# A change to a kernel

A Trainium2 kernel in raw Bass. Each change is traced through the code before it is run; then its result is given, and at the end why.

## The inputs

From the reference program:

~~~python
kernel_name = 'mk_conv_seq_d4_conv_nchw512_24daa1'
~~~

The reference program's inputs, by name, type and shape:

~~~text
x: float32 [2, 512, 32, 32]
L0_conv_bn1_g: float32 [512]
L0_conv_bn1_b: float32 [512]
L0_conv_bn2_g: float32 [512]
L0_conv_bn2_b: float32 [512]
L0_conv_qw: float32 [8, 64, 64]
L0_conv_kw: float32 [8, 64, 64]
L0_conv_vw: float32 [8, 64, 64]
L0_conv_out_w: float32 [512, 512]
L0_conv_out_b: float32 [512]
L0_conv_off_dw_w: float32 [64, 1, 6, 6]
L0_conv_off_dw_b: float32 [64]
L0_conv_off_pw_w: float32 [2, 64]
L0_conv_cpb_w1: float32 [2, 128]
L0_conv_cpb_b1: float32 [128]
L0_conv_cpb_w2: float32 [128, 128]
L0_conv_cpb_b2: float32 [128]
L0_conv_cpb_w3: float32 [128, 1]
L0_conv_cpb_b3: float32 [1]
L0_conv_mlp_w1: float32 [2048, 512]
L0_conv_mlp_b1: float32 [2048]
L0_conv_mlp_w2: float32 [512, 2048]
L0_conv_mlp_b2: float32 [512]
L1_conv_dw_w: float32 [256, 1, 3, 3]
L1_conv_dw_b: float32 [256]
L1_conv_pw_w: float32 [512, 256, 1, 1]
L1_conv_pw_b: float32 [512]
L1_conv_off_w: float32 [18, 512, 3, 3]
L1_conv_off_b: float32 [18]
L1_conv_dc_w: float32 [512, 512, 3, 3]
L1_conv_dc_b: float32 [512]
L1_conv_ln_g: float32 [512]
L1_conv_ln_b: float32 [512]
L1_conv_a_dw_w: float32 [256, 1, 3, 3]
L1_conv_a_dw_b: float32 [256]
L1_conv_a_pw_w: float32 [512, 256, 1, 1]
L1_conv_a_pw_b: float32 [512]
L2_conv_wq: float32 [64, 512]
L2_conv_bq: float32 [64]
L2_conv_wk: float32 [64, 512]
L2_conv_bk: float32 [64]
L2_conv_wv: float32 [512, 512]
L2_conv_bv: float32 [512]
L2_conv_gamma: float32 [1]
L3_conv_gn_scale: float32 [512]
L3_conv_gn_bias: float32 [512]
L3_conv_W_qkv: float32 [512, 1536]
L3_conv_b_qkv: float32 [1536]
L3_conv_W_out: float32 [512, 512]
L3_conv_b_out: float32 [512]
~~~

## The kernel

This version passes the check below. Parts that the changes do not touch are left out, as marked.

~~~python
from contextlib import ExitStack
import math
import numpy as np
import concourse.bass as bass
from concourse import mybir
F32 = mybir.dt.float32
F32R = mybir.dt.float32r
BF16 = mybir.dt.bfloat16
I32 = mybir.dt.int32
U32 = mybir.dt.uint32
ALU = mybir.AluOpType
ACT = mybir.ActivationFunctionType
AX = mybir.AxisListType
P = 128
B, C, H, W = 2, 512, 32, 32
HW = H * W
TOK = B * HW
CT = C // P
NF = 512
NT = TOK // NF
GROUPS, DH = 8, 64
# ... lines 22 to 28 left out
    def sb(self, name, shape, dt=F32, side=None):
        return self.stack.enter_context(self.nc.sbuf_tensor(f"{self.tag}_{name}", shape, dt, side=side))
    def ps(self, name, shape):
        return self.stack.enter_context(self.nc.psum_tensor(f"{self.tag}_{name}", shape, F32))
    def sem(self, name):
        sem = self.stack.enter_context(self.nc.semaphore(f"{self.tag}_{name}"))
        self.used.append(sem)
        return sem
# ... lines 37 to 45 left out
def layer0_sampling(nc, d, g):
    with ExitStack() as stack:
# ... lines 48 to 50 left out
        V = g["V"]
        XN = g["X"]
# ... lines 53 to 64 left out
        XNT = s.sb("xnt", [P, PAIRS, HW // P, P])
# ... lines 66 to 68 left out
        SM = XN[:].rearrange("p t n -> p (t n)").rearrange("p (c k) -> p c k", c=HW // P)
# ... lines 70 to 74 left out
        zeroed, s1_ready, xn_ready = s.sem("zeroed"), s.sem("s1_ready"), s.sem("xn_ready")
# ... lines 76 to 97 left out
        def _(sp):
# ... lines 99 to 103 left out
            sp.wait_ge(zeroed, 1)
            for gh in range(2):
                rows = slice(gh * DH, gh * DH + DH)
# ... lines 107 to 113 left out
        def _(pool):
            pool.memset(QW[:], 0.0)
            pool.memset(KW[:], 0.0).then_inc(zeroed, 1)
            pool.memset(QP[:], 0.0).then_inc(zeroed, 1)
            pool.memset(KBD[:], 0.0)
            pool.memset(VBD[:], 0.0)
            pool.memset(PWB[:], 0.0).then_inc(zeroed, 1)
            pool.wait_ge(hx_ready, 1)
            for c in range(HW // P):
# ... lines 123 to 125 left out
        def _(pe):
# ... lines 127 to 136 left out
            for i in range(PAIRS * 2):
# ... lines 138 to 141 left out
                for k in range(4):
                    col = b * HW + (half * 4 + k) * P
# ... lines 144 to 153 left out
            pe.wait_ge(sm_ready, HW // P)
            for pr in range(PAIRS):
                for gh in range(2):
                    for c in range(HW // P):
                        mm = pe.matmul(pk[gh * DH:(gh + 1) * DH, pr, :],
                                       XNT[:, pr, c, gh * DH:(gh + 1) * DH],
                                       SM[:, c, (pr * 2 + gh) * NJ:(pr * 2 + gh + 1) * NJ],
                                       start=(c == 0), stop=(c == HW // P - 1))
# ... lines 162 to 167 left out
            for pr in range(PAIRS):
                for gh in range(2):
                    r = slice(gh * DH, gh * DH + DH)
# ... lines 171 to 174 left out
        def _(act):
# ... lines 176 to 195 left out
            act.activation(HX[:], HX[:], ACT.Relu, bias=1.0, scale=-1.0).then_inc(hx_ready, 1)
            for c in range(HW // P):
# ... lines 198 to 207 left out
                act.activation(HYA[:, c % 2, :], HYA[:, c % 2, :], ACT.Relu, bias=1.0, scale=-1.0
                               ).then_inc(hy_ready, 1)
        @block.vector
        def _(v):
# ... lines 212 to 218 left out
            v.wait_ge(zeroed, 3)
            for xy in range(2):
                for gh in range(2):
                    r = slice(gh * DH, gh * DH + DH)
                    v.tensor_copy(PWB[r, xy, gh, :], V("off_pw_w", xy)[r].broadcast_to([DH, P])).then_inc(pwb_ready, 1)
# ... lines 224 to 265 left out
            for xy in range(2):
                th = TH[:, xy].rearrange("p a g j -> p (a g) j")
                v.scalar_tensor_tensor(VG[:, xy, :].rearrange("p (a j) -> p a j", j=NJ), th, 4.0,
                                       jg[:, xy, :].unsqueeze(1).broadcast_to([P, 2 * PAIRS, NJ]),
# ... lines 270 to 279 left out
            for xy in range(2):
                r = slice(xy * DH, xy * DH + DH)
                v.tensor_tensor(NTM[r], VG[r, xy, :].rearrange("p (g e) -> p g e", e=8),
                                vec[r, V.at["j_mask"]:V.at["j_mask"] + 8].unsqueeze(1).broadcast_to([DH, P, 8]),
                                ALU.mult).then_inc(pos_step, 1)
            v.wait_ge(pos_step, 2)
            for xy in range(2):
                r = slice(xy * DH, xy * DH + DH)
                v.tensor_reduce(NTB[r, :], NTM[r], AX.X, ALU.add).then_inc(pos_step, 1)
            v.wait_ge(pos_step, 4)
            gq = vec[:, V.at["grid_q"]:V.at["grid_q"] + 32]
            v.tensor_tensor(U[0], gq.unsqueeze(1).broadcast_to([P, P, 32]),
                            NTB[:].unsqueeze(2).broadcast_to([P, P, 32]), ALU.subtract).then_inc(pos_step, 1)
# ... lines 293 to 312 left out
            for gh in range(2):
                r = slice(gh * DH, gh * DH + DH)
# ... lines 315 to 317 left out
            for gh in range(2):
                r = slice(gh * DH, gh * DH + DH)
# ... lines 320 to 322 left out
def layer0_bias(nc, d, g):
    with ExitStack() as stack:
# ... lines 325 to 332 left out
        EXP = s.sb("exp", [P, 2, HW], BF16)
        PARTS = s.sb("parts", [P, 2, 3, 2, W])
        W1X = s.sb("w1x", [P, 3, 2, P], BF16)
        SUM = s.sb("sum", [P, 4, NF])
# ... lines 337 to 361 left out
        XY = (slice(0, DH), slice(DH, P))
        FREE = 4
        ON_ACT = [t for t in range(TPI) if t % 8 in (0, 2, 3, 4, 6, 7)]
        def by_act(i, t):
            return i * len(ON_ACT) + FREE + sum(u <= t for u in ON_ACT) - sum(u - TPI > t for u in ON_ACT)
        def by_vector(i, t):
            return i * (TPI - len(ON_ACT)) + FREE + sum(u <= t for u in range(TPI) if u not in ON_ACT) \
                - sum(u - TPI > t for u in range(TPI) if u not in ON_ACT)
        def products(t):
            return t // TPI * FPI + sum(u <= t % TPI for u in range(TPI) if u not in ADDED)
# ... lines 372 to 375 left out
        def spread(eng, group, slot, axis, done):
            src = POS[XY[axis], group, :]
            eng.tensor_copy(EXP[XY[axis], slot].rearrange("p (y x) -> p y x", x=W),
                            (src if axis == 0 else src.rearrange("p o y -> p y o")).broadcast_to([DH, H, W])).then_inc(done, 1)
# ... lines 380 to 383 left out
        def _(sp):
# ... lines 385 to 395 left out
            store(slice(ITERS, ITERS + 1))
# ... lines 397 to 399 left out
        def _(pool):
# ... lines 401 to 407 left out
            def add(i, half, k, first=False):
# ... lines 409 to 415 left out
                elif not first:
                    pool.wait_ge(r2_ready, i * TPI + ADDED[n - 4] + 1 - TPI)
                pool.tensor_tensor(SUM[:, n % 4, :].rearrange("p (y x) -> p y x", x=W),
                                   PARTS[:, slot, key, 0:1, :].broadcast_to([P, H // 2, W]),
                                   PARTS[:, slot, key, 1:2, queries * (H // 2):(queries + 1) * (H // 2)]
                                   .rearrange("p o y -> p y o").broadcast_to([P, H // 2, W]), ALU.add).then_inc(sum_ready, 1)
# ... lines 422 to 428 left out
            spread(pool, slice(1, 2), 1, 0, exp_ready)
            add(0, 0, 2, True)
            spread_y(0, slice(1, 2), 1, 3)
# ... lines 432 to 450 left out
            spread(pool, slice(0, 1), 0, 0, exp_ready)
            add(ITERS - 1, 1, 1)
            spread_y(ITERS, slice(0, 1), 0, ITERS * API - LAST + 2)
# ... lines 454 to 456 left out
        def _(pe):
# ... lines 458 to 487 left out
            for slot in range(2):
                layer1_parts(slice(slot, slot + 1), slot)
# ... lines 490 to 495 left out
            with pe.Fori(0, ITERS) as i:
                nxt = (i + 1) % ITERS
                for t in range(TPI):
# ... lines 499 to 511 left out
                    k, bank = t % 4, t % 3
# ... lines 513 to 518 left out
                    pe.matmul(z2[:, bank, :], W2A[:], R1[:, k, :], start=True, stop=False)
                    pe.matmul(z2[:, bank, :], W2B[:], R1[:, k, :], start=False, stop=False)
                    pe.wait_ge(r2_ready, i * TPI + t + 1)
                    pe.matmul(z2[:, bank, :], W2A[:], R2[:, k, :], start=False, stop=True).then_inc(z2_ready, 1)
# ... lines 523 to 558 left out
        def _(v):
# ... lines 560 to 570 left out
            for axis in range(2):
                spread(v, slice(0, 1), 0, axis, first_exp)
# ... lines 573 to 597 left out
def layer0_attention(nc, d, g):
    with ExitStack() as stack:
        s = Scope(nc, stack, "att")
        Q, KBD, VBD, AO, ident = g["Q"], g["KBD"], g["VBD"], g["AO"], g["ident"]
        NC = HW // P
        qf, af = Q[:].rearrange("p t n -> p (t n)"), AO[:].rearrange("p t n -> p (t n)")
        BS = s.sb("bs", [P, 3, HW])
        E = s.sb("e", [P, 3, NC * 2, NJ])
        AT = s.sb("at", [P, 2, HW])
        MX, SU = s.sb("mx", [P, 2, NC * 2]), s.sb("su", [P, 2, NC * 2])
        ps = s.ps("ps", [P, 2, NC, P])
        pa = s.ps("pa", [P, NC, P])
# ... lines 610 to 613 left out
        at_mm, at_ready, pv_mm, out_ready = s.sem("at_mm"), s.sem("at_ready"), s.sem("pv_mm"), s.sem("out_ready")
# ... lines 615 to 624 left out
        def _(pe):
            def products(a):
# ... lines 627 to 629 left out
                for c in range(NC):
                    pe.matmul(ps[:, a % 2, c, :], qf[:, a * HW + c * P:a * HW + (c + 1) * P], KBD[:, a, :],
# ... lines 632 to 634 left out
            def turn(a):
# ... lines 636 to 638 left out
                for c in range(NC):
                    mm = pe.transpose(pa[:, c, :], E[:, a % 3, 2 * c:2 * c + 2, :].rearrange("p h j -> p (h j)"), ident[:])
                    if c % 4 == 3:
                        mm.then_inc(at_mm, 1)
            def values(a):
                for n in range(2):
                    pe.wait_ge(at_ready, 2 * a + n + 1)
                    if a:
                        pe.wait_ge(out_ready, 2 * a - 1 + n)
# ... lines 648 to 659 left out
        def _(v):
            def shift(a):
# ... lines 662 to 664 left out
                v.tensor_reduce(MX[:, u, :], sim, AX.X, ALU.max).then_inc(maxed, 1)
# ... lines 666 to 668 left out
                v.tensor_tensor(E[:, a % 3], sim, MX[:, u, :].unsqueeze(2).broadcast_to([P, NC * 2, NJ]), ALU.subtract
                                ).then_inc(shifted, 1)
            def divide(a):
                u = a % 2
                v.wait_ge(exp_done, a + 1)
                v.tensor_reduce(SU[:, u, :], E[:, a % 3], AX.X, ALU.add).then_inc(summed, 1)
                v.wait_ge(summed, a + 1)
                v.reciprocal(SU[:, u, :], SU[:, u, :]).then_inc(inverted, 1)
                v.wait_ge(inverted, a + 1)
                v.tensor_tensor(E[:, a % 3], E[:, a % 3], SU[:, u, :].unsqueeze(2).broadcast_to([P, NC * 2, NJ]), ALU.mult
                                ).then_inc(e_ready, 1)
            shift(0)
            shift(1)
            for a in range(PAIRS):
                divide(a)
# ... lines 684 to 686 left out
        def _(act):
# ... lines 688 to 690 left out
            def outputs(a):
                for n in range(2):
                    act.wait_ge(pv_mm, 2 * a + n + 1)
                    act.copy(af[:, a * HW + n * NF:a * HW + (n + 1) * NF], pv[:, n, :]).then_inc(out_ready, 1)
            exponentials(0)
            for a in range(PAIRS):
                if a + 1 < PAIRS:
                    exponentials(a + 1)
                for n in range(2):
# ... lines 700 to 702 left out
                    act.copy(AT[:, a % 2, n * NF:(n + 1) * NF], pa[:, 4 * n:4 * n + 4, :].rearrange("p c i -> p (c i)")
# ... lines 704 to 707 left out
def layer0_mlp(nc, d, g):
    with ExitStack() as stack:
        s = Scope(nc, stack, "mlp")
        X, AO, WO, W1, W2, V = g["X"], g["AO"], g["WO"], g["W1"], g["W2"], g["V"]
# ... lines 712 to 720 left out
        py = s.ps("py", [P, CT, NF])
# ... lines 722 to 740 left out
        def _(pe):
            def three(out, i, cols, xa, xb, first, last):
                a, b = WA[:, i % RING, cols], WB[:, i % RING, cols]
                pe.matmul(out, a, xa, start=first, stop=False)
# ... lines 745 to 749 left out
            with pe.Fori(0, NT) as n:
# ... lines 751 to 753 left out
                def second(m):
# ... lines 755 to 758 left out
                    for o in range(CT):
                        if m == 0:
                            pe.wait_ge(y_ready, n * CT + o + 1)
                        mm = three(py[:, o, :], i, slice(o * P, (o + 1) * P), HA[:, m % 2, :], HB[:, m % 2, :],
                                   m == 0, m == HT - 1)
                    mm.then_inc(h_free, 1)
                for m in range(CT):
                    pe.wait_ge(hid_ready, n * HT + m + 1)
                    for k in range(CT):
# ... lines 768 to 771 left out
                        mm = three(ph[:, m, :], k, slice(m * P, (m + 1) * P), AA[:, k, :], AB[:, k, :], k == 0, k == CT - 1)
                    mm.then_inc(proj_mm, 1)
                for m in range(HT):
# ... lines 775 to 780 left out
                    for k in range(CT):
# ... lines 782 to 784 left out
                        mm = three(ph[:, m % 4, :], i, slice(k * P, (k + 1) * P), XA[:, k, :], XB[:, k, :],
# ... lines 786 to 834 left out
        def _(v):
# ... lines 836 to 839 left out
            with v.Fori(0, NT) as n:
# ... lines 841 to 848 left out
                for m in range(CT):
                    v.wait_ge(proj_mm, n * CT + m + 1 + CT)
                    v.scalar_tensor_tensor(X[:, m, col], ph[:, m, :], V("out_b", m), X[:, m, col], ALU.add, ALU.add
# ... lines 852 to 855 left out
                    v.tensor_scalar(FULL[:, m % 2, :], X[:, m, col], s2[:, m:m + 1], V("bn2_b", m), ALU.mult, ALU.add
# ... lines 857 to 868 left out
                for m in range(CT):
                    v.scalar_tensor_tensor(X[:, m, col], py[:, m, :], V("mlp_b2", m), X[:, m, col], ALU.add, ALU.add
                                           ).then_inc(y_ready, 1)
def layer1_front(nc, d, g):
    with ExitStack() as stack:
        s = Scope(nc, stack, "cf")
        X, D, IDX, WT, GATE, V, ident = g["X"], g["D"], g["IDX"], g["WT"], g["GATE"], g["V"], g["ident"]
# ... lines 876 to 879 left out
        S = NT * TAPS * 4
# ... lines 881 to 883 left out
        PW = s.sb("pw", [P, K2, C])
# ... lines 885 to 893 left out
        A = {n: s.sb(n, [P, S]) for n in ("py", "px", "fy", "fx", "gy", "gx")}
# ... lines 895 to 898 left out
        junk = s.sb("junk", [P, HW])
# ... lines 900 to 904 left out
        w_in, zeroed, xp_ready, dw_step = s.sem("w_in"), s.sem("zeroed"), s.sem("xp_ready"), s.sem("dw_step")
# ... lines 906 to 910 left out
        at, pooled, pool_dw, gate_mm, ga_ready, gsum, gate = (s.sem("at"), s.sem("pooled"), s.sem("pool_dw"),
                                                              s.sem("gate_mm"), s.sem("ga_ready"), s.sem("gsum"),
                                                              s.sem("gate"))
# ... lines 914 to 922 left out
        def _(sp):
            sp.dma_start(PW[:], d["pw_wT"].rearrange("(k p) o -> p k o", p=P)).then_inc(w_in, 16)
            sp.dma_start(APW[:], d["a_pw_wT"].rearrange("(k p) o -> p k o", p=P)).then_inc(w_in, 16)
            sp.dma_start(GRID[:], d["sample_grid"]).then_inc(grid_in, 16)
            sp.wait_ge(zeroed, 3)
# ... lines 928 to 942 left out
        def _(pool):
            pool.memset(XP[:], 0.0).then_inc(zeroed, 1)
            pool.memset(DP[:], 0.0).then_inc(zeroed, 1)
            pool.memset(OFW[:], 0.0).then_inc(zeroed, 1)
            for b in range(B):
                for m in range(CT):
                    pool.wait_ge(d_ready, b * CT + m + 1)
                    pool.tensor_copy(D[:, m, b * HW:(b + 1) * HW].rearrange("p (h w) -> p h w", h=H),
                                     DP[:, m, b, 2:2 + H, 2:2 + W]).then_inc(kept, 1)
        @block.tensor
        def _(pe):
            pe.wait_ge(w_in, 16 * (2 + CT))
            for n in range(NT):
                pe.wait_ge(dw_step, TAPS * K2 * (n // 2 + 1))
                for m in range(CT):
                    if n:
                        pe.wait_ge(d_raw, (n - 1) * CT + m + 1)
                    for k in range(K2):
                        mm = pe.matmul(pp[:, m, :], PW[:, k, m * P:(m + 1) * P], DW[:, k, n * NF:(n + 1) * NF],
# ... lines 962 to 992 left out
        def _(act):
            act.wait_ge(zeroed, 1)
            for b, t in HALVES:
                act.copy(XP[:, t * B + b, 1:H + 1, 1:W + 1], X[:, t, b * HW:(b + 1) * HW].rearrange("p (h w) -> p h w", h=H)
                         ).then_inc(xp_ready, 1)
            for k in range(K2):
                for b in range(B):
                    act.activation(junk[:], X[:, K2 + k, b * HW:(b + 1) * HW], ACT.Copy, scale=1.0 / HW,
                                   accum_out=POOLED[:, k, b, 1:2]).then_inc(pooled, 1)
                    act.wait_ge(pooled, k * B + b + 1)
            act.wait_ge(zeroed, 3)
# ... lines 1004 to 1027 left out
        def _(v):
            for i, (b, t) in enumerate(HALVES):
                v.wait_ge(xp_ready, i + 1)
                o = DW[:, t, b * HW:(b + 1) * HW].rearrange("p (h w) -> p h w", h=H)
# ... lines 1032 to 1039 left out
            for k in range(K2):
                for b in range(B):
                    v.tensor_reduce(POOLED[:, k, b, 0:1], X[:, K2 + k, b * HW:(b + 1) * HW], AX.X, ALU.max).then_inc(at, 1)
# ... lines 1043 to 1057 left out
            v.reciprocal(RS[:], RS[:]).then_inc(rstd, 1)
# ... lines 1059 to 1110 left out
def layer1_deform(nc, d, g):
    with ExitStack() as stack:
        s = Scope(nc, stack, "dc")
        X, D, IDX, WT, GATE, V, ident, DCW = (g["X"], g["D"], g["IDX"], g["WT"], g["GATE"], g["V"], g["ident"], g["DCW"])
# ... lines 1115 to 1117 left out
        IS = s.sb("is", [P, SPN], U32)
# ... lines 1119 to 1123 left out
        ONE = s.sb("one", [P, P])
# ... lines 1125 to 1145 left out
        def _(pool):
            pool.memset(ONE[:], 1.0 / C).then_inc(ones_ready, 1)
            def gather(n, k, first):
                if not (first and k < RING):
# ... lines 1150 to 1167 left out
        def _(v):
# ... lines 1169 to 1179 left out
            def norm(n, step):
# ... lines 1181 to 1184 left out
                if step == 3:
                    v.wait_ge(std, n + 1)
                    v.reciprocal(MR, MR).then_inc(rstd, 1)
# ... lines 1188 to 1190 left out
                if step == 4:
# ... lines 1192 to 1194 left out
                    for m in range(CT):
                        o = X[:, m, bass.ds(n * NF, NF)]
# ... lines 1197 to 1208 left out
        def _(pe):
# ... lines 1210 to 1226 left out
            def norm(n, step):
                if step == 0:
                    pe.wait_ge(dc_ready, n * CT + 2 * CT)
                    for m in range(CT):
                        mm = pe.matmul(pm[:, 0, :], ONE[:], DC[:, m, :], start=(m == 0), stop=(m == CT - 1))
                    mm.then_inc(mean_mm, 1)
                if step == 1:
                    for m in range(CT):
                        pe.wait_ge(squared, n * CT + m + 1)
                        pe.matmul(pm[:, 1, :], ONE[:], SQ[:, m % 2, :], start=(m == 0), stop=(m == CT - 1)).then_inc(var_mm, 1)
# ... lines 1237 to 1261 left out
        def _(act):
# ... lines 1263 to 1273 left out
            def norm(n, step):
# ... lines 1275 to 1283 left out
                if step == 3:
                    for m in range(CT):
                        act.wait_ge(normed, n * CT + m + 1)
                        act.activation(DC[:, m, :], DC[:, m, :], ACT.Sigmoid, bias=V("ln_b", m), scale=V("ln_g", m)
# ... lines 1288 to 1301 left out
def layer2(nc, d, g):
    with ExitStack() as stack:
        s = Scope(nc, stack, "lin")
        X, V, ident = g["X"], g["V"], g["ident"]
        D, NC = DH, HW // P
# ... lines 1307 to 1322 left out
        ONE = s.sb("one", [P, 1])
        pq, pk = s.ps("pq", [D, NF]), s.ps("pk", [P, NC, D])
        px, pa = s.ps("px", [P, 2, C]), s.ps("pa", [P, 2, NF])
        pkx, pks = s.ps("pkx", [D, C]), s.ps("pks", [D, NF])
        w_in, one, q_mm, q_raw, k_mm, k_raw = (s.sem("w_in"), s.sem("one"), s.sem("q_mm"), s.sem("q_raw"),
# ... lines 1328 to 1347 left out
        def _(pe):
            def queries(n):
                if n:
                    pe.wait_ge(q_raw, n)
                for k in range(CT):
                    mm = pe.matmul(pq[:], WQ[:, k, :], X[:, k, n * NF:(n + 1) * NF], start=(k == 0), stop=(k == CT - 1))
                mm.then_inc(q_mm, 1)
            def keys(b):
                if b:
                    pe.wait_ge(k_raw, b)
                for c in range(NC):
                    at = b * HW + c * P
                    for k in range(CT):
                        mm = pe.matmul(pk[:, c, :], X[:, k, at:at + P], WK[:, k, :], start=(k == 0), stop=(k == CT - 1))
                mm.then_inc(k_mm, 1)
            def pixels(b):
                for c in range(NC):
# ... lines 1365 to 1367 left out
                    for k in range(CT):
                        mm = pe.transpose(px[:, i % 2, k * P:(k + 1) * P], X[:, k, b * HW + c * P:b * HW + (c + 1) * P],
                                          ident[:])
                    mm.then_inc(xt_mm, 1)
            def key_products(b):
# ... lines 1373 to 1380 left out
                for c in range(NC):
                    mm = pe.matmul(pks[:, 0:1], KR[:, b, c, :], ONE[:], start=(c == 0), stop=(c == NC - 1))
# ... lines 1383 to 1392 left out
            def outputs(b):
# ... lines 1394 to 1400 left out
                for n in range(2 * b, 2 * b + 2):
                    pe.wait_ge(qn_ready, n + 1)
                    for m in range(CT):
# ... lines 1404 to 1406 left out
                        pe.matmul(pa[:, i % 2, :], KV[:, b, m * P:(m + 1) * P], QN[:, n, :], start=True, stop=True
                                  ).then_inc(at_mm, 1)
            pe.wait_ge(w_in, 80)
            pe.wait_ge(one, 1)
            for b in range(B):
                keys(b)
# ... lines 1413 to 1422 left out
        def _(pool):
            pool.memset(ONE[:], 1.0).then_inc(one, 1)
# ... lines 1425 to 1428 left out
        def _(act):
            def keys(b):
                act.wait_ge(k_low, b + 1)
                act.activation(KM[:, b], KM[:, b], ACT.Exp, scale=PARAM).then_inc(k_exp, 1)
# ... lines 1433 to 1435 left out
            def query_exp(n):
                act.wait_ge(q_low, n + 1)
                act.activation(QM[:, n, :], QM[:, n, :], ACT.Exp, scale=PARAM).then_inc(q_exp, 1)
            act.wait_ge(w_in, 80)
            for b in range(B):
                keys(b)
# ... lines 1442 to 1454 left out
        def _(v):
            def outputs(b):
                for n in range(2 * b, 2 * b + 2):
                    v.wait_ge(n_mm, n + 1)
                    v.reciprocal(RN[:, n, :], norms[n % 2]).then_inc(rn_ready, 1)
# ... lines 1460 to 1462 left out
                for n in range(2 * b, 2 * b + 2):
                    for m in range(CT):
                        o = X[:, m, n * NF:(n + 1) * NF]
                        v.wait_ge(at_mm, n * CT + m + 1)
                        v.scalar_tensor_tensor(o, pa[:, (n * CT + m) % 2, :], V("gamma"), o, ALU.mult, ALU.add
                                               ).then_inc(x_ready, 1)
            v.wait_ge(w_in, 80)
            for b in range(B):
                v.wait_ge(k_mm, b + 1)
                v.tensor_tensor(KT[:, b], pk[:], BK[:].unsqueeze(1).broadcast_to([P, NC, D]), ALU.add).then_inc(k_raw, 1)
# ... lines 1473 to 1493 left out
                v.tensor_scalar(KSB[:, b, :], KS[:, b:b + 1].broadcast_to([D, D]), 1e-10, None, ALU.add).then_inc(ksb_ready, 1)
# ... lines 1495 to 1501 left out
def layer3_front(nc, d, g):
    with ExitStack() as stack:
        s = Scope(nc, stack, "gn")
        X, V = g["X"], g["V"]
        qk_parts, v_heads = g["qk_parts"], g["v_heads"]
        NC, HEADS, RING = HW // P, C // DH, 4
# ... lines 1508 to 1526 left out
        def _(sp):
            sp.dma_start(g["x_dram"], X[:].rearrange("p t n -> p (t n)")).then_inc(x_out, 16)
# ... lines 1529 to 1567 left out
                    for k in range(CT):
                        mm = pe.matmul(pq[:, m % RING, :], WQK[:, k, m * P:(m + 1) * P], HN[:, k, bass.ds(n * NF, NF)],
                                       start=(k == 0), stop=(k == CT - 1))
                    mm.then_inc(qk_mm, 1)
        @block.scalar
        def _(act):
            act.wait_ge(step, 4)
            act.activation(RS[:], DV[:], ACT.Sqrt, bias=V("eps6")).then_inc(std, 1)
            act.wait_ge(step, 8)
            for b in range(B):
                for m in range(2, CT):
                    act.activation(HN[:, m, b * HW:(b + 1) * HW], X[:, m, b * HW:(b + 1) * HW], ACT.Identity,
                                   bias=SH[:, m, b:b + 1], scale=RS[:, m, b:b + 1]).then_inc(hn_a, 1)
            with act.Fori(0, NT) as n:
                for m in range(2 * CT):
                    act.wait_ge(qk_mm, n * 2 * CT + m + 1)
                    act.wait_ge(part_out[m % RING], n * 32 * PER + 32 * (m // RING) + 16)
                    act.activation(R1[:, m % RING, :], pq[:, m % RING, :], ACT.Identity, bias=V("b_qk", m)).then_inc(r1_ready, 1)
        @block.vector
        def _(v):
            for m in range(CT):
                for n in range(NT):
                    v.bn_stats(ST[:, m, n, :], X[:, m, n * NF:(n + 1) * NF]).then_inc(stats, 1)
            v.wait_ge(stats, CT * NT)
            for m in range(CT):
                for b in range(B):
                    v.bn_aggr(MV[:, m, b, :], ST[:, m, b * 2:b * 2 + 2, :].rearrange("p a q -> p (a q)")).then_inc(mv_ready, 1)
            v.wait_ge(avg_mm, 1)
            v.tensor_copy(GM[:], pg[:, 0, 0:CT * B * 2].rearrange("p (m b q) -> p m b q", m=CT, b=B)).then_inc(step, 1)
            v.wait_ge(step, 1)
            v.tensor_tensor(DV[:], MV[:, :, :, 0], GM[:, :, :, 0], ALU.subtract).then_inc(step, 1)
            v.wait_ge(step, 2)
            v.tensor_tensor(DV[:], DV[:], DV[:], ALU.mult).then_inc(step, 1)
            v.wait_ge(avg_mm, 2)
            v.tensor_tensor(DV[:], pg[:, 1, 0:CT * B].rearrange("p (m b) -> p m b", m=CT), GM[:, :, :, 1], ALU.add
                            ).then_inc(step, 1)
            v.wait_ge(std, 1)
            v.reciprocal(RS[:], RS[:]).then_inc(step, 1)
            v.wait_ge(step, 5)
            v.tensor_tensor(RS[:], RS[:], V("gn_scale", 0, CT).unsqueeze(2).broadcast_to([P, CT, B]), ALU.mult).then_inc(step, 1)
            v.wait_ge(step, 6)
            v.tensor_tensor(SH[:], GM[:, :, :, 0], RS[:], ALU.mult).then_inc(step, 1)
            v.wait_ge(step, 7)
            v.tensor_tensor(SH[:], V("gn_bias", 0, CT).unsqueeze(2).broadcast_to([P, CT, B]), SH[:], ALU.subtract).then_inc(step, 1)
            v.wait_ge(step, 8)
            for b in range(B):
                for m in range(2):
                    v.tensor_scalar(HN[:, m, b * HW:(b + 1) * HW], X[:, m, b * HW:(b + 1) * HW], RS[:, m, b:b + 1],
                                    SH[:, m, b:b + 1], ALU.mult, ALU.add).then_inc(hn_v, 1)
            v.sem_inc(r2_ready, RING)
            for i in range(CHUNKS):
                v.wait_ge(v_mm, i + 1)
                if i >= RING:
                    v.wait_ge(v_out[i % RING], 16 * (i // RING))
                v.tensor_tensor(VE[:, i % RING, :], pv[:, i % 2, :], BV[:], ALU.add).then_inc(v_ready, 1)
            with v.Fori(0, NT) as n:
                for m in range(2 * CT):
                    v.wait_ge(r1_ready, n * 2 * CT + m + 1)
                    v.scalar_tensor_tensor(R2[:, m % RING, :], pq[:, m % RING, :], V("b_qk", m),
                                           R1[:, m % RING, :].bitcast(F32), ALU.add, ALU.subtract).then_inc(r2_ready, 1)
def layer3_attention(nc, d, g):
    with ExitStack() as stack:
        s = Scope(nc, stack, "sa")
        AO, ident = g["AO"], g["ident"]
        qk_parts, v_heads = g["qk_parts"], g["v_heads"]
        af = AO[:].rearrange("p t n -> p (t n)")
        NC = HW // P
        STEPS = 2 * NC
        UNITS = 2 * NC
        SLOTS = 3
        GS = CT * B
        ADDS = 2 * (NC - 1)
        QA = s.sb("qa", [P, SLOTS, 2, HW], F32R)
        KA = s.sb("ka", [P, SLOTS, 2, HW], F32R)
        KB = s.sb("kb", [DH + 2, SLOTS, 2, HW], F32R)
        QB = s.sb("qb", [DH + 2, SLOTS, 2, HW], F32R)
        VS = s.sb("vs", [P, 2, 2, NC, DH])
        ET = g["X"][:].rearrange("p t (k u n) -> p (t k) u n", u=2, n=NF)
        ACC = s.sb("acc", [P, 2, 2, NF])
        MX = s.sb("mx", [P, UNITS])
# ... lines 1648 to 1659 stand in the diff
        loaded = [s.sem(f"loaded{j}") for j in range(SLOTS)]
# ... lines 1661 to 1674 stand in the diff
                t, b = divmod(pair, B)
                j = pair % SLOTS
                q = [qk_parts[t, b, part].rearrange("(u e) n -> e u n", e=DH) for part in range(2)]
                k = [qk_parts[CT + t, b, part].rearrange("(u e) n -> e u n", e=DH) for part in range(2)]
                sp.dma_start(QA[0:DH, j].bitcast(F32), q[0]).then_inc(loaded[j], 16)
                sp.dma_start(KA[0:DH, j].bitcast(F32), k[0]).then_inc(loaded[j], 16)
                sp.dma_start(QA[DH:P, j].bitcast(F32), q[1]).then_inc(loaded[j], 16)
# ... lines 1682 to 1687 stand in the diff
                    sp.dma_start(VS[:, pair % 2, u], v_heads[b, t * 2 + u]).then_inc(values_in[pair % 2], 16)
            def maxima(pair):
                sp.wait_ge(mt_done, pair + 1)
                for u in range(2):
                    for part in range(2):
                        row, src = DH + part, (part * 2 + u) * NC
                        sp.dma_start(QB[row:row + 1, pair % SLOTS, u, :].bitcast(F32).rearrange("a (j n) -> a j n", n=P),
                                     MT[src:src + NC, pair % 2, :].bitcast(F32)).then_inc(m_in[pair % 2], 16)
            load(0)
            load_values(0)
# ... lines 1698 to 1703 stand in the diff
                if pair and pair + 2 < GS:
                    sp.wait_ge(b_mm, pair * 2 * STEPS)
                    load(pair + 2)
                if pair and pair + 1 < GS:
                    sp.wait_ge(pv_mm, 2 * pair)
                    load_values(pair + 1)
                if pair + 1 < GS:
                    maxima(pair + 1)
# ... lines 1712 to 1717 stand in the diff
                    h = pair * 2 + half
                    for k in range(1, NC):
                        for u in range(2):
                            acc = ACC[:, half, u, :]
                            pool.wait_ge(exp_done, (h * NC + k) * 2 + u + 1)
                            if k > 1:
                                pool.wait_ge(added, h * ADDS + (k - 2) * 2 + u + 1)
                            elif h >= 2:
                                pool.wait_ge(sum_mm, (h - 2) * 2 + u + 1)
                            pool.tensor_tensor(acc, ET[:, 0, u, :] if k == 1 else acc, ET[:, k, u, :], ALU.add
                                               ).then_inc(added, 1)
        @block.tensor
        def _(pe):
# ... lines 1731 to 1743 stand in the diff
                    pe.wait_ge(mt_done, pair)
                pe.transpose(pt[:, 0:P], MM[:].rearrange("p a j -> p (a j)").bitcast(F32), ident[:]).then_inc(m_mm, 1)
            def second_pass(pair, u, c):
                half, k = divmod(c, NC)
                j, keys, cols = pair % SLOTS, slice(k * P, (k + 1) * P), slice(half * NF, (half + 1) * NF)
                i = (pair * STEPS + c) * 2 + u
                if i >= 2:
                    pe.wait_ge(exp_done, i - 1)
                pe.matmul(pb[:, u, :], KA[:, j, u, keys], QA[:, j, u, cols], start=True, stop=False)
                pe.matmul(pb[:, u, :], KB[:, j, u, keys], QB[:, j, u, cols], start=False, stop=True).then_inc(b_mm, 1)
            def values(pair, c):
                half, k = divmod(c, NC)
                if k == 0 and pair:
                    pe.wait_ge(out_ready, (pair - 1) * 2 + half + 1)
                for u in range(2):
                    pe.wait_ge(exp_done, (pair * STEPS + c) * 2 + u + 1)
                    mm = pe.matmul(po[u * DH:(u + 1) * DH, half, :], VS[:, pair % 2, u, k, :], ET[:, k, u, :],
                                   start=(k == 0), stop=(k == NC - 1))
                if k == NC - 1:
                    mm.then_inc(pv_mm, 1)
            def sums(pair, half):
# ... lines 1765 to 1778 stand in the diff
            for pair in range(GS):
# ... lines 1780 to 1805 stand in the diff
        def _(act):
            def copy_maxima(pair):
                act.wait_ge(m_mm, pair + 1)
                if pair >= 2:
                    act.wait_ge(m_in[pair % 2], pair // 2 * 64)
                act.copy(MT[:, pair % 2, :], pt[:, 0:P]).then_inc(mt_done, 1)
            copy_maxima(0)
            for pair in range(GS):
                for c in range(STEPS):
                    half, k = divmod(c, NC)
                    h = pair * 2 + half
                    for u in range(2):
                        act.wait_ge(b_mm, (pair * STEPS + c) * 2 + u + 1)
                        if h:
                            act.wait_ge(added, (h - 1) * ADDS + (max(k, 1) - 1) * 2 + u + 1)
                        act.activation(ET[:, k, u, :], pb[:, u, :], ACT.Exp, scale=DH ** -0.5).then_inc(exp_done, 1)
                    if c == TURN and pair + 1 < GS:
                        copy_maxima(pair + 1)
# ... lines 1824 to 1863 stand in the diff
                            if AT_STEP[n] == c:
# ... lines 1865 to 1875 stand in the diff
        X, AO, V = g["X"], g["AO"], g["V"]
        WO = g["W_OUT"]
        py = s.ps("py", [P, 2 * CT, NF])
        y_mm, x_ready, stored = s.sem("y_mm"), s.sem("x_ready"), s.sem("stored")
        x_in = s.sem("x_in")
        block = s.block()
        BANKS = 2 * CT
        @block.sync
        def _(sp):
            sp.dma_start(X[:].rearrange("p t n -> p (t n)"), g["x_dram"]).then_inc(x_in, 16)
            for n in range(NT):
                b, half = divmod(n, 2)
                for m in range(CT):
                    sp.wait_ge(x_ready, n * CT + m + 1)
                    sp.dma_start(out.rearrange("b (t p) h w -> t p b (h w)", p=P)[m, :, b, half * NF:(half + 1) * NF],
                                 X[:, m, n * NF:(n + 1) * NF]).then_inc(stored, 16)
            sp.wait_ge(stored, 16 * NT * CT)
        @block.tensor
        def _(pe):
            for n in range(NT):
                for m in range(CT):
                    i = n * CT + m
                    if i >= BANKS:
                        pe.wait_ge(x_ready, i - BANKS + 1)
                    for k in range(CT):
                        mm = pe.matmul(py[:, i % BANKS, :], WO[:, k, m * P:(m + 1) * P], AO[:, k, n * NF:(n + 1) * NF],
                                       start=(k == 0), stop=(k == CT - 1))
                    mm.then_inc(y_mm, 1)
        @block.vector
        def _(v):
            v.wait_ge(x_in, 16)
            for n in range(NT):
                for m in range(CT):
                    i = n * CT + m
                    o = X[:, m, n * NF:(n + 1) * NF]
                    v.wait_ge(y_mm, i + 1)
                    v.scalar_tensor_tensor(o, py[:, i % BANKS, :], V("b_out", m), o, ALU.add, ALU.add).then_inc(x_ready, 1)
class Columns:
    def __init__(self):
        self.at, self.n, self.tile = {}, 0, None
    def add(self, name, width):
        self.at[name] = self.n
        self.n += width
    def __call__(self, name, col=0, n=1):
        return self.tile[:, self.at[name] + col:self.at[name] + col + n]
WEIGHT_COLUMNS = [("bn1_g", 4), ("bn1_b", 4), ("bn2_g", 4), ("bn2_b", 4), ("out_b", 4), ("mlp_b1", 16), ("mlp_b2", 4),
                  ("off_dw_b", 1), ("off_dw_w", 36), ("off_pw_w", 2), ("cpb_b2", 1), ("cpb_w3", 1), ("cpb_b3", 1),
                  ("pw_b", 4), ("off_b", 1), ("dw_w", 18), ("dw_b", 2), ("a_dw_w", 18), ("a_dw_b", 2), ("a_pw_b", 4),
                  ("dc_b", 4), ("ln_g", 4), ("ln_b", 4), ("bq", 1), ("gamma", 1),
                  ("gn_scale", 4), ("gn_bias", 4), ("b_qk", 8), ("b_out", 4)]
SHAPE_COLUMNS = [("neg_px", 1), ("neg_py", 8), ("w_part", 3), ("u_part", 3), ("u_one", 1), ("j_mask", 8),
                 ("grid_q", 32), ("j_grid", 128),
                 ("eps5", 1), ("eps6", 1)]
def columns():
    c = Columns()
    for name, width in WEIGHT_COLUMNS + SHAPE_COLUMNS:
        c.add(name, width)
    return c
def shape_columns():
    f = np.float32
    p = np.arange(P)
    axis, j8, term = p // 64, (p // 8) % 8, p % 8
    u_of = np.array([0, 1, 2, 0, 1, 0, 9, 9])
    w_of = np.array([0, 0, 0, 1, 1, 2, 0, 1])
    up, wp = u_of[term], w_of[term]
    one = ((term >= 6) & ~((axis == 1) & (term == 7))).astype(f)
    wp = np.where((axis == 1) & (term == 6), 2, wp)
    cols = [(-(p % W)).astype(f)[:, None],
            np.stack([-(4 * c + p // W) for c in range(8)], 1).astype(f),
            np.stack([wp == k for k in range(3)], 1).astype(f),
            np.stack([up == k for k in range(3)], 1).astype(f),
            one[:, None],
            np.stack([j8 == k for k in range(8)], 1).astype(f),
            np.broadcast_to(f(2.0) * np.arange(32, dtype=f) / f(31) - f(1.0), (P, 32)),
            np.broadcast_to(np.concatenate([np.arange(64) % 8, np.arange(64) // 8]).astype(f), (P, 128)),
            np.full((P, 1), 1e-5, f), np.full((P, 1), 1e-6, f)]
    return np.concatenate(cols, axis=1).astype(f)
def sample_grid():
    n, tap, q = (a.reshape(1, -1) for a in np.meshgrid(np.arange(NT), np.arange(9), np.arange(4), indexing="ij"))
    p = np.arange(P)[:, None]
    return np.stack([(n % 2) * (NF // W) + q * (P // W) + p // W + tap // 3 - 1, p % W + tap % 3 - 1 + 0 * n,
                     (n // 2) * (H + 4) * (W + 4) + 2 * (W + 4) + 2 + 0 * p], axis=1).astype(np.float32)
def lay_out(inputs):
    i = {k.replace("_conv", ""): np.asarray(v) for k, v in inputs.items()}
    col = lambda a: a.reshape(-1, P).T
    both = lambda a: np.concatenate([a, a], axis=0)
    taps = lambda a: a.reshape(-1, P, 9).transpose(1, 0, 2).reshape(P, -1)
    qkv = lambda a: a.reshape(-1, C // DH, 3, DH).transpose(0, 2, 1, 3).reshape(-1, 3 * C).squeeze()
    every = lambda a: np.broadcast_to(a.reshape(1, -1), (P, a.size))
# ... lines 1965 to 1990 left out
def build(nc, d, out):
    Scope.used.clear()
    with ExitStack() as stack:
# ... lines 1994 to 1997 left out
        g["X"] = s.sb("x", [P, CT, TOK])
        with ExitStack() as l0:
            a = Scope(nc, l0, "l0")
            SPARE = 16
            g["bias_dram"] = nc.dram_tensor("bias_dram", (SPARE + GROUPS * B * NJ, HW), F32).ap()
# ... lines 2003 to 2012 left out
            def prefetch(sp):
                for t in range(CT):
                    sp.dma_start(g["X"][:, t, :].rearrange("p (b n) -> p b n", b=B),
# ... lines 2016 to 2034 left out
        with ExitStack() as l3:
# ... lines 2036 to 2050 left out
            g["qk_parts"] = nc.dram_tensor("qk_parts", (2 * CT, B, 2, P, HW), F32).ap()
            g["x_dram"] = nc.dram_tensor("layer3_input", (P, CT * TOK), F32).ap()
            g["v_heads"] = nc.dram_tensor("v_heads", (B, C // DH, P, HW // P, DH), F32).ap()
# ... lines 2054 to 2073 left out
~~~

## The check

Each version is built for the chip and then run in the instruction-level simulator with its race detector on. The run must end, and the outputs must be finite and agree with the reference within bounds. A version can fail by a data race, a semaphore race, a deadlock, NaN or inf, wrong values, a read of memory that it has not written, or a refusal by the build. The simulator fills memory that was never written with NaN and refuses most reads of bytes that still belong to an earlier tile. The race detector takes semaphore waits and drains, with what follows from them, as order. Queue order serves between TensorE's matmuls and transposes, except in the row-tile case below; on another engine it does not order a compute instruction's write after an earlier compute instruction's read, whatever the distance. It also counts as data races, when nothing orders them, two engines on one PSUM bank and 32-partition quadrant, reads included; two matmuls from different row tiles of one tiling mode into one bank and quadrant; and two Pool instructions in which different Q7 cores both read or both write the same 16 partitions, the cores being counted from each operand's start partition. A wait on an engine's compute instruction covers its earlier compute instructions. Most reads of SBUF or PSUM bytes last written under another tensor's name are refused, padding included.

## Change 1, to the kernel above

~~~diff
--- before.py
+++ after.py
@@ -1648,12 +1648,14 @@
         MM = s.sb("mm", [P, 2, UNITS], F32R)
         MT = s.sb("mt", [2 * UNITS, 2, P], F32R)
         RC = s.sb("rc", [P, NF])
-        ONE, NEG = s.sb("one", [P, DH]), s.sb("neg", [P, 1])
+        ONE, ZERO = s.sb("one", [P, DH]), s.sb("zero", [2, HW])
+        MXP = s.sb("mxp", [P, UNITS, 2])
         pa, pb = s.ps("pa", [P, 2, NF]), s.ps("pb", [P, 2, NF])
         po = s.ps("po", [P, 2, NF])
         pt, psm = s.ps("pt", [2 * UNITS, NF]), s.ps("psm", [P, NF])
-        ones_set, neg_set, rows_set, zeroed = s.sem("ones_set"), s.sem("neg_set"), s.sem("rows_set"), s.sem("zeroed")
+        ones_set, rows_set, zeroed = s.sem("ones_set"), s.sem("rows_set"), s.sem("zeroed")
         a_mm, max_done, m_step, m_mm, mt_done = (s.sem(n) for n in ("a_mm", "max_done", "m_step", "m_mm", "mt_done"))
+        m_joined = s.sem("m_joined")
         b_mm, exp_done, pv_mm, added, sum_mm, rec_done, out_ready = (
             s.sem(n) for n in ("b_mm", "exp_done", "pv_mm", "added", "sum_mm", "rec_done", "out_ready"))
         wo_in = s.sem("wo_in")
@@ -1661,14 +1663,19 @@
         values_in = [s.sem(f"values_in{b}") for b in range(2)]
         m_in = [s.sem(f"maxima_in{b}") for b in range(2)]
         block = s.block()
-        AT_STEP = [0, 1, 2, 2, 3, 4, 5, 6, 6, 7, 8, 9, 10, 11, 12, 13]
-        TURN = 14
+        AT_STEP = [0, 1, 2, 2, 3, 4, 5, 6, 6, 7, 8, 9, 9, 10, 11, 12]
+        TURN = 13
+        SUMS_1, SUMS_0 = 3, 10
+        PIECES = 4
+        PW = NF // PIECES
         def bank(pair, n):
             return (pa, pb)[n % 2] if pair == 0 else pa
-        def row_bank_uses(pair, n):
+        def maxima_taken(pair, n, half):
             if pair == 0:
                 return max(0, n - 1)
-            return pair * UNITS + n
+            return max(UNITS, UNITS + ((pair - 1) * UNITS + n) * 2 - 1 + half)
+        def loads(pair):
+            return sum(6 if p < SLOTS else 7 for p in range(pair % SLOTS, pair + 1, SLOTS))
         @block.sync
         def _(sp):
             def load(pair):
@@ -1682,6 +1689,9 @@
                 sp.dma_start(KA[DH:P, j].bitcast(F32), k[0]).then_inc(loaded[j], 16)
                 sp.dma_start(KB[0:DH, j].bitcast(F32), k[1]).then_inc(loaded[j], 16)
                 sp.dma_start(QB[0:DH, j].bitcast(F32), q[0]).then_inc(loaded[j], 16)
+                if pair >= SLOTS:
+                    sp.dma_start(QB[DH:DH + 2, j].bitcast(F32), ZERO[:].unsqueeze(1).broadcast_to([2, 2, HW])
+                                 ).then_inc(loaded[j], 16)
             def load_values(pair):
                 t, b = divmod(pair, B)
                 for u in range(2):
@@ -1698,6 +1708,7 @@
             load(1)
             load_values(1)
             load(2)
+            sp.wait_ge(zeroed, SLOTS + 1)
             sp.dma_start(g["W_OUT"][:], d["w_out"].rearrange("(k p) m -> p k m", p=P)).then_inc(wo_in, 16)
             maxima(0)
             for pair in range(GS):
@@ -1712,6 +1723,13 @@
             sp.wait_ge(wo_in, 16)
         @block.gpsimd
         def _(pool):
+            for j in range(SLOTS):
+                pool.memset(KB[DH:DH + 2, j].rearrange("p u n -> p (u n)").bitcast(F32), -1.0).then_inc(rows_set, 1)
+                pool.memset(QB[DH:DH + 2, j].rearrange("p u n -> p (u n)").bitcast(F32), 0.0).then_inc(zeroed, 1)
+            pool.wait_ge(rows_set, SLOTS)
+            pool.wait_ge(zeroed, SLOTS)
+            pool.memset(ZERO[:], 0.0).then_inc(zeroed, 1)
+            pool.wait_ge(zeroed, SLOTS + 1)
             pool.memset(ONE[:], 1.0).then_inc(ones_set, 1)
             for pair in range(GS):
                 for half in range(2):
@@ -1731,13 +1749,13 @@
             def first_pass(pair, n):
                 u, c = divmod(n, NC)
                 j, cols, out = pair % SLOTS, slice(c * P, (c + 1) * P), bank(pair, n)
-                if row_bank_uses(pair, n):
-                    pe.wait_ge(max_done, row_bank_uses(pair, n))
                 for half in range(2):
+                    if maxima_taken(pair, n, half):
+                        pe.wait_ge(max_done, maxima_taken(pair, n, half))
                     keys = slice(half * NF, (half + 1) * NF)
                     pe.matmul(out[:, half, :], QA[:, j, u, cols], KA[:, j, u, keys], start=True, stop=False)
-                    mm = pe.matmul(out[:, half, :], QB[:, j, u, cols], KB[:, j, u, keys], start=False, stop=True)
-                mm.then_inc(a_mm, 1)
+                    pe.matmul(out[:, half, :], QB[:, j, u, cols], KB[:, j, u, keys], start=False, stop=True
+                              ).then_inc(a_mm, 1)
             def turn_maxima(pair):
                 pe.wait_ge(m_step, (pair + 1) * 2)
                 if pair:
@@ -1765,14 +1783,14 @@
                 h = pair * 2 + half
                 pe.wait_ge(added, (h + 1) * ADDS)
                 if h:
-                    pe.wait_ge(rec_done, h)
+                    pe.wait_ge(rec_done, h * PIECES)
                 for u in range(2):
                     pe.matmul(psm[u * DH:(u + 1) * DH, :], ONE[:], ACC[:, half, u, :], start=True, stop=True
                               ).then_inc(sum_mm, 1)
             pe.wait_ge(ones_set, 1)
             pe.wait_ge(rows_set, SLOTS)
             pe.wait_ge(zeroed, SLOTS)
-            pe.wait_ge(loaded[0], 96)
+            pe.wait_ge(loaded[0], loads(0) * 16)
             for n in range(UNITS):
                 first_pass(0, n)
             turn_maxima(0)
@@ -1780,26 +1798,27 @@
                 for c in range(STEPS):
                     if c == 0:
                         if pair + 1 < GS:
-                            pe.wait_ge(loaded[(pair + 1) % SLOTS], ((pair + 1) // SLOTS + 1) * 96)
-                            pe.wait_ge(zeroed, SLOTS + max(0, pair + 2 - SLOTS))
+                            pe.wait_ge(loaded[(pair + 1) % SLOTS], loads(pair + 1) * 16)
                         pe.wait_ge(values_in[pair % 2], (pair // 2 + 1) * 32)
                         pe.wait_ge(m_in[pair % 2], (pair // 2 + 1) * 64)
                     for u in range(2):
                         second_pass(pair, u, c)
+                    units = [n for n in range(UNITS) if AT_STEP[n] == c]
                     if pair + 1 < GS:
-                        for n in range(UNITS):
-                            if AT_STEP[n] == c:
-                                first_pass(pair + 1, n)
+                        if units:
+                            first_pass(pair + 1, units[0])
                         if c == TURN:
                             turn_maxima(pair + 1)
                     if c:
                         values(pair, c - 1)
                     elif pair:
                         values(pair - 1, STEPS - 1)
-                    if c == 3 and pair:
+                    if c == SUMS_1 and pair:
                         sums(pair - 1, 1)
-                    if c == 11:
+                    if c == SUMS_0:
                         sums(pair, 0)
+                    if pair + 1 < GS and len(units) > 1:
+                        first_pass(pair + 1, units[1])
             values(GS - 1, STEPS - 1)
             sums(GS - 1, 1)
         @block.scalar
@@ -1824,40 +1843,43 @@
         @block.vector
         def _(v):
             def unit_max(pair, n):
-                v.wait_ge(a_mm, pair * UNITS + n + 1)
-                v.tensor_reduce(MX[:, n:n + 1], bank(pair, n)[:].rearrange("p h n -> p (h n)"), AX.X, ALU.max
-                                ).then_inc(max_done, 1)
+                if pair == 0:
+                    v.wait_ge(a_mm, n * 2 + 2)
+                    v.tensor_reduce(MX[:, n:n + 1], bank(0, n)[:].rearrange("p h n -> p (h n)"), AX.X, ALU.max
+                                    ).then_inc(max_done, 1)
+                else:
+                    for half in range(2):
+                        v.wait_ge(a_mm, (pair * UNITS + n) * 2 + half + 1)
+                        v.tensor_reduce(MXP[:, n, half:half + 1], pa[:, half, :], AX.X, ALU.max).then_inc(max_done, 1)
             def maxima(pair):
-                v.wait_ge(max_done, (pair + 1) * UNITS)
                 if pair:
+                    v.wait_ge(max_done, UNITS + pair * UNITS * 2)
+                    v.tensor_tensor(MX[:], MXP[:, :, 0], MXP[:, :, 1], ALU.max).then_inc(m_joined, 1)
+                    v.wait_ge(m_joined, pair)
                     v.wait_ge(m_mm, pair)
+                else:
+                    v.wait_ge(max_done, UNITS)
                 v.tensor_copy(MM[:, 0, :], MX[:]).then_inc(m_step, 1)
                 v.wait_ge(m_step, pair * 2 + 1)
                 v.tensor_tensor(MM[:, 1, :], MX[:], MM[:, 0, :].bitcast(F32), ALU.subtract).then_inc(m_step, 1)
-            def divide(pair, half):
+            def invert(pair, half, piece):
+                h = pair * 2 + half
+                cols = slice(piece * PW, (piece + 1) * PW)
+                if piece == 0:
+                    v.wait_ge(sum_mm, (h + 1) * 2)
+                    if h:
+                        v.wait_ge(out_ready, h)
+                v.reciprocal(RC[:, cols], psm[:, cols]).then_inc(rec_done, 1)
+            def scale(pair, half):
                 h = pair * 2 + half
                 at = pair * HW + half * NF
-                v.wait_ge(sum_mm, (h + 1) * 2)
-                if h:
-                    v.wait_ge(out_ready, h)
-                v.reciprocal(RC[:], psm[:]).then_inc(rec_done, 1)
-                v.wait_ge(rec_done, h + 1)
+                v.wait_ge(rec_done, (h + 1) * PIECES)
                 v.wait_ge(pv_mm, h + 1)
                 v.tensor_tensor(af[:, at:at + NF], po[:, half, :], RC[:], ALU.mult).then_inc(out_ready, 1)
-            v.memset(NEG[:], -1.0).then_inc(neg_set, 1)
-            v.wait_ge(neg_set, 1)
-            for j in range(SLOTS):
-                v.tensor_copy(KB[DH:DH + 2, j].rearrange("p u n -> p (u n)"), NEG[DH:DH + 2, :].broadcast_to([2, 2 * HW])
-                              ).then_inc(rows_set, 1)
-                v.memset(QB[DH:DH + 2, j].rearrange("p u n -> p (u n)").bitcast(F32), 0.0).then_inc(zeroed, 1)
             for n in range(UNITS):
                 unit_max(0, n)
             maxima(0)
             for pair in range(GS):
-                if pair and pair + 2 < GS:
-                    v.wait_ge(b_mm, pair * 2 * STEPS)
-                    v.memset(QB[DH:DH + 2, (pair + 2) % SLOTS].rearrange("p u n -> p (u n)").bitcast(F32), 0.0
-                             ).then_inc(zeroed, 1)
                 for c in range(STEPS):
                     if pair + 1 < GS:
                         for n in range(UNITS):
@@ -1865,11 +1887,15 @@
                                 unit_max(pair + 1, n)
                         if c == TURN - 1:
                             maxima(pair + 1)
-                    if c == 3 and pair:
-                        divide(pair - 1, 1)
-                    if c == 11:
-                        divide(pair, 0)
-            divide(GS - 1, 1)
+                    for half, first in ((1, SUMS_1), (0, SUMS_0)):
+                        h = pair * 2 + half - 2 * half
+                        if h >= 0 and first <= c < first + PIECES:
+                            invert(pair - half, half, c - first)
+                        if h >= 0 and c == first + PIECES - 1:
+                            scale(pair - half, half)
+            for piece in range(PIECES):
+                invert(GS - 1, 1, piece)
+            scale(GS - 1, 1)
 def layer3_project(nc, d, g, out):
     with ExitStack() as stack:
         s = Scope(nc, stack, "op")
~~~

### Trace

1. The diff, hunk by hunk.
 - Tiles: NEG goes; ZERO [2, HW] and MXP [P, UNITS, 2] arrive. neg_set goes, m_joined arrives.
 - Constants: AT_STEP is remapped, TURN goes 14 to 13, SUMS_1 = 3, SUMS_0 = 10, PIECES = 4, PW = 128. row_bank_uses becomes maxima_taken; loads(pair) is new.
 - SP: a seventh DMA per load for pair >= SLOTS writes zeros to QB rows 64-65; SP waits zeroed >= 4 before W_OUT and maxima(0).
 - Pool: memsets of KB and QB rows and of ZERO, before ONE.
 - PE: first_pass waits and increments per half; sums waits rec_done in quarters; the second unit of a step moves after sums.
 - Vector: per-half maxima for pair > 0, a join into MX, reciprocal in four pieces, and the old memsets go.

2. Sizes: P=128, NC=8, STEPS=16, UNITS=16, SLOTS=3, GS=8, ADDS=14. SBUF per partition: ZERO adds 4096 bytes and MXP adds 128; NEG (4 bytes) goes. Listed in the scope: QA, KA, KB, QB 4 x 24576 = 98304; VS 2*2*8*64*4 = 8192; ACC 8192; MX 64; MM 128; MT 1024; RC 2048; ONE 256; ZERO 4096; MXP 128; total 122432. Outside: X 4*2048*4 = 32768, AO presumably the same 32768, W_OUT 4*512*4 = 8192. That sums to 196160 of about 212992 bytes (208 KiB). Vector columns (351 floats, 1404 bytes) and ident (512) bring it to about 198100. Other residents stand in omitted lines, but the margin is about 15 KB on this count, so it is not within 5 KiB. PSUM: pa 2, pb 2, po 2, pt 1, psm 1 = 8 banks, unchanged.

3. Pool memsets. KB[64:66, j] viewed "p u n -> p (u n)", bitcast F32, value -1.0: 2 partitions from 64, legal start. The earlier code wrote through tensor_copy into F32R and memset through a bitcast; -1.0 and 0.0 are exact in any rounding. The old QB memset already used the bitcast view into F32R. Would a matmul with F32R operands object to KB written as F32? QB rows and all DMA writes already go through bitcast(F32). No line objects. Pool may write SBUF. All memsets only write; KB, QB different bytes.

4. Pool to Pool hazards. Two Pool instructions where different Q7 cores both write the same 16 partitions, counted from each operand's start partition: a memset at start partition 64 is done by core 0 counted from the start, on partitions 64-65. ZERO at start 0 is core 0 on partitions 0-1. ONE at start 0 spans all, core 4 on partitions 64-79. So ONE against KB/QB would be different cores on the same 16 partitions 64-79. The waits rows_set >= 3 and zeroed >= 3, then zeroed >= 4, precede ONE, so order is held. Among the KB and QB memsets it is core 0 every time. ZERO against KB: the same core 0, on different partitions. Later tensor_tensor on ACC starts at 0 over 128, the same mapping as ONE. Closed by "pool.wait_ge(zeroed, SLOTS + 1)".

5. Semaphore counts of zeroed: 3 from QB and 1 from ZERO, total 4. PE waits zeroed >= SLOTS = 3. Is it ambiguous whether 3 can be met by ZERO's increment? ZERO's memset issues after zeroed >= 3, so 3 is reached only by the QB memsets. PE's rows_set >= 3 likewise. The race question: an unordered increment 4 after a wait for 3 is ordinary monotone counting on one engine. Closed.

6. SP's first order: load(0), load_values(0), load(1), load_values(1), load(2), then zeroed >= 4, W_OUT, maxima(0). load writes QB[0:64], no clash with rows 64-65. maxima(0) writes QB[64], QB[65] of slot 0 after mt_done >= 1; that follows PE's turn_maxima(0), which followed first passes that waited zeroed. The later load(3) in pair 1 reads ZERO, which the wait >= 4 orders before. The DMA source is ZERO[:].unsqueeze(1).broadcast_to([2, 2, HW]): dim 0 is 2 partitions, step 0 over u, then HW; a source may repeat, as the Trainium skill's DMA page says. Destination QB[64:66, j] is [2, 2, 1024]. Shapes match, dtypes F32 both (bitcast), no cast.

7. Semaphore loaded. loads(p): p=0: 6, p=1: 6, p=2: 6, p=3: range(0,4,3) = 0,3 gives 13, p=4: 13, p=5: 13, p=6: 0,3,6 gives 20, p=7: 20. DMAs in load: QA two, KA two, KB one, QB one = 6, with the seventh for pair >= 3. PE waits loads*16: 96, 208, 320. A sum over two loads in flight on one semaphore: load(p+3) on slot j is issued only after b_mm shows pair p done, and PE waited the full earlier count. Full totals are waited each time, so no partial count is met by different increments.

8. Slot reuse. SP: at pair >= 1, wait b_mm >= pair*32, then load(pair+2). b_mm pair*32 means all second passes of pairs 0..pair-1, so slot (pair-1)%3 = (pair+2)%3 is free of second_pass readers. First pass of pair-1 in that slot was earlier on PE. The ZERO DMA overwrites rows 64-65, last written by maxima(pair-1), whose DMAs incremented m_in; PE waited m_in >= (.)*64 before second_pass(pair-1), and b_mm follows. A write after a DMA write is thus ordered through PE's b_mm. Then maxima(pair+2) writes the same rows on the same queue: issued after mt_done >= pair+3, which needs PE's first_pass(pair+2) after loaded. Closed by "pe.wait_ge(loaded[(pair + 1) % SLOTS], loads(pair + 1) * 16)".

9. maxima itself in the SP loop: after load(pair+2), maxima(pair+1) waits mt_done >= pair+2. At pair=1, load(3) waits b_mm >= 32 (pair 0 finished), load_values(2) waits pv_mm >= 2: the last values of pair 0 run in pair 1, c=0. maxima(2) then waits mt_done 3 during pair 1. PE at pair 1, c=0 waits loaded for pair 2 (loaded in the prologue) and m_in[1] >= 64 from maxima(1), issued at SP pair 0. At pair 2, c=0, PE waits loaded[0] >= 208 from load(3) issued at SP pair 1. SP pair 1 load_values(2) waits pv_mm 2, which comes from values(0,15) at PE pair 1. No cycle. The old PE wait on zeroed per pair is replaced by the seventh DMA in the count.

10. maxima_taken and the pair 0 bank counts. Pair 0: each unit gives one max_done, bank pa for even n, pb for odd. first_pass(0, n) waits max_done >= n-1: unit n-2 reduced gives n-1. Right, for both halves (the two halves share one reduce). a_mm: two per unit, and unit_max waits n*2+2. Right.
 Pair >= 1: max_done total before (pair, n, half) is UNITS + ((pair-1)*16 + n)*2 + half. The predecessor on that half-bank is unit n-1, same half, whose count upon completion is UNITS + ((pair-1)*16 + n - 1)*2 + half + 1 = UNITS + (..+n)*2 - 1 + half. It matches. For pair 1, n=0, half 0: 15, max with 16 gives 16. Half 1: 16. So pair 0 all reduced. For pair 2, n=0: 16+32-1 = 47 for half 0 and 48 for half 1, total of pair 1 being 48. Matches.

11. Is max_done monotone by one engine with waits exact? Only Vector increments it. Vector order: unit order n ascending inside each pair; a_mm in PE order is also ascending. Vector's a_mm wait for pair >= 1: (pair*16+n)*2+half+1. Right.

12. PSUM banks: pa half 0 and half 1 are separate 2 KiB banks. PE writing half 1 of unit n while Vector reads half 0 of it: different banks. pb is not touched by first_pass for pair >= 1. Pair 0's odd units use pb, and second_pass(0, 0, 0) writes pb[:, 0]: PE in-between ran turn_maxima(0), which waits m_step >= 2, after Vector waited max_done 16. Closed. For pair 0, c=0: i=0 and 1 have no exp_done wait, which this covers.

13. MX and MXP ownership. maxima(pair>0): waits max_done UNITS + pair*32, i.e. 48 for pair 1. Total after pair 1's units: 16+32 = 48. Right. Then MX written by tensor_tensor. Earlier readers of MX: Vector's tensor_copy and subtract of the preceding maxima (m_step 2*pair). A write after an earlier read on another engine than TensorE is not ordered by the queue: does something order it? Vector waits max_done 48, its own later instructions; a wait on an engine's compute instruction covers its earlier compute instructions, and the units' reduces of this pair come after the preceding maxima on Vector. So the completed reduces cover the subtract. Good.
 MXP written by unit_max(pair+1, n): readers were the join of the preceding maxima, which was waited by m_joined >= pair, then everything later follows. Closed. MX write at pair 0 is first.
 MXP[:, :, 0] is [P, 16] at step 2, legal. Both inputs start in the same quadrant. All of MXP is written before reading: units 0..15, both halves.

14. MM reuse: tensor_copy after m_mm >= pair (transpose of pair-1 done). MM[:,1] likewise. The subtract's read of MX after the join: m_joined waited. Closed.

15. AT_STEP on Vector and PE. AT_STEP has 16 entries: 0,1,2,2,3,4,5,6,6,7,8,9,9,10,11,12. Units per step: step 2: n=2,3; 6: n=7,8; 9: n=11,12; others one; step 13-15: none. PE issues units[0] and units[1], all 16 covered in order. Vector maxima(pair+1) at c == TURN-1 = 12, after unit 15 at step 12. PE turn at c=13, waiting m_step (pair+2)*2. Good. ACT at c == TURN = 13 copies maxima after its exponentials of step 13: it waits m_mm, PE issues transpose at step 13 after second_pass(13). PE second_pass(14) waits exp_done of step 13. Fine.

16. Deadlock at step 2: PE runs first_pass(n=2), values(1), then first_pass(n=3), which waits on Vector's reduce of unit 2. Vector's order: step 2 units 2, 3 before invert pieces. At step 3 Vector does unit 4 (waits a_mm from PE step 3, first_pass is before sums), then invert(pair-1, 1, 0) waiting sum_mm from sums in PE step 3. Before sums, PE step 3 needs max_done of unit 3 (Vector step 2), exp_done via ACT, and added. Pool's additions need exp_done and, for h>=2, sum_mm(h-2).
 out_ready >= h in invert(piece 0): from scale of h-1 at c first+3: earlier on Vector. Steps: SUMS_1 pieces at c=3..6, scale at 6; SUMS_0 pieces 10..13, scale at 13.

17. scale(pair, 0) at c=13 waits pv_mm >= h+1 with h = 2*pair: values(pair, 7) is issued by PE at c=8. Fine. scale(pair-1,1) at c=6 waits values(pair-1, 15), issued at pair c=0. Fine. PE values(pair, c) with k==0: values(pair, 0) at c=1 waits out_ready >= (pair-1)*2+1, which is scale(pair-1, 0) at Vector c=13 of the prior pair. values(pair, 8) at c=9 waits out_ready >= (pair-1)*2+2, which is scale(pair-1,1) at Vector c=6. Vector reaches c=6 and before c=6's scale runs units 7, 8 of step 6, issued by PE at step 6; PE at 9 is later. PE's c=1 of pair: fine.

18. PE sums(pair, 0) at c=10 waits added >= (h+1)*14, Pool adding steps k=1..7 of half 0; exp for c=7 is long done. With h, rec_done >= h*4: the four inverts of h-1. For sums(pair, 0), h-1 is (pair-1, 1), pieces at Vector c=3..6. For sums(pair-1,1) at c=3, h-1 = (pair-1, 0), pieces at c=10..13 of the earlier pair. Fine. For PE c=10, units: AT_STEP 10 is n=13. Vector c=10 unit 13 first, then invert(pair,0,0). PE's first_pass(13) waits unit 12's maxima (Vector step 9). Good.

19. The next sums waits h*4 of rec_done. PE and Vector therefore never overlap. RC writes: pieces wait out_ready >= h only at piece 0; later pieces follow on the same engine after that wait. scale reads RC after rec_done (h+1)*4. rec_done increments: four per h, Vector only. Closed.

20. h in the loop: for half 1, h = pair*2 + 1 - 2 = 2*(pair-1)+1, passes -1 for pair 0, so skipped; for half 0, h = 2*pair. Calls invert(pair-half, half, ...). In the last pair 7: both run; at the end invert(7, 1, 0..3) and scale. Those cover sums(GS-1,1). For pair 7, no unit steps. PE's c == SUMS_0 sums there. All counts: rec_done 64 at the end.

21. Vector's removed waits: neg_set, b_mm and the zeroed memsets went together; unit_max(0, 0) now waits a_mm 2 at once. Vector has no other reader of those rows. PE's rows_set wait still precedes the first matmul; PE's ones_set >= 1 now comes after Pool's chain, which has no dependency on PE. What of F32R matmul contraction: QB[:, j, u, cols] covers 66 rows, K = 66, all written: 0-63 by DMA, 64-65 by memset.

22. ACT's ET wait: added for (h-1), unchanged. ET lies over X, which SP sent to x_dram earlier, unchanged. PE row tiles: KB matmul has 66 rows from start 0, unchanged. Could splitting a_mm by half leave an ordering gap for KA/QA slot loads? Slot reload rests on b_mm, later than first_pass on PE. Closed.

23. The pt bank: transpose(pair+1) at c=13 needs copy_maxima(pair) done; "pe.wait_ge(mt_done, pair)" is there. The join's m_mm wait is unchanged. MT reuse by m_in is unchanged.

24. Weighing. No data race, count mismatch or cycle came out. The riskiest new access is the zero DMA into QB[64:66, j], closed by loads(pair + 1) * 16 on PE and b_mm on SP; next is the Pool memset pair at partition 64 against ONE, closed by the zeroed and rows_set waits. Left over are a builder rule on the F32 memset of an F32R tile (used before on QB) and residents of SBUF in omitted lines. A pass is forecast.

Verdict before the run: it passes the check (chance of passing: 85 in 100).

### Result

The version passed the check. It also gave the right result on a Trainium2 chip.

## Why change 1 passed

A near version failed with a data race:

~~~text
RaceCondition: Serialization hazard (Pool instruction with Q7 core 0 writing SBUF partitions 64-79 then Pool instruction with Q7 core 4 writing SBUF partitions 64-79): the earlier instruction is Pool instruction #1362 and engine Pool is only synchronized with Pool instructions through #1356 when the current instruction issues; two Q7 cores both reading, or both writing, the same 16 SBUF partitions at the same time can corrupt data and hang the Pool engine (seen on trn2 hardware). Make the Pool engine wait for the earlier instruction's completion before it issues the current one.
Earlier instruction:
[cut]
~~~

From that version to this one:

~~~diff
--- before.py
+++ after.py
@@ -1727,5 +1727,8 @@
                 pool.memset(KB[DH:DH + 2, j].rearrange("p u n -> p (u n)").bitcast(F32), -1.0).then_inc(rows_set, 1)
                 pool.memset(QB[DH:DH + 2, j].rearrange("p u n -> p (u n)").bitcast(F32), 0.0).then_inc(zeroed, 1)
+            pool.wait_ge(rows_set, SLOTS)
+            pool.wait_ge(zeroed, SLOTS)
             pool.memset(ZERO[:], 0.0).then_inc(zeroed, 1)
+            pool.wait_ge(zeroed, SLOTS + 1)
             pool.memset(ONE[:], 1.0).then_inc(ones_set, 1)
             for pair in range(GS):
~~~

The riskiest spot is the new run of Pool memsets. `pool.memset(KB[DH:DH + 2, j]...` and its QB twin start at partition 64, and the cores are counted from the operand's start, so core 0 writes partitions 64-65. `pool.memset(ONE[:], 1.0)` starts at 0 over 128 partitions, so core 4 writes 64-79. Queue order on Pool does not separate the two. The lines that do are `pool.wait_ge(rows_set, SLOTS)` and `pool.wait_ge(zeroed, SLOTS)`, which cover all six row memsets, and `pool.wait_ge(zeroed, SLOTS + 1)`, which covers ZERO before ONE.

The near version lacks exactly these three waits. Its message names core 0 writing partitions 64-79, then core 4 writing the same, with Pool synchronized only through an earlier instruction. That fits a row memset followed by ONE's memset; the operands are cut off, so the pair is likely, not named. The deciding rule comes from the message and the check's statement. The GPSIMD page supports the general part: consecutive Pool instructions are no barrier between cores.

The trace in hindsight. The forecast was right. Step 4 decided it: it counted cores from the start partition, found core 0 against core 4 on 64-79, and closed it with the waits; the near version's message confirms that hazard. Step 10's "Half 1: 16" holds: for pair 1, n=0, half 1, the code gives max(16, 16 + 0 - 1 + 1) = 16. Steps 2 and 24 rested on tiles in omitted lines (AO's size was presumed); the build settles the space doubt and the F32 memset through a bitcast. The pass settles for the simulator the zero DMA into QB rows, the per-half counts and the split reciprocal; the chip run gave the right result as well.

To carry over. When memsets on a few partitions move to Pool beside a full-height Pool write, count the Q7 cores from each operand's start partition and look for a completion wait between instructions whose different cores write the same 16 partitions.
